# A change to a kernel

A Trainium2 kernel in raw Bass. Each change is traced through the code before it is run; then its result is given, and at the end why.

## The inputs

From the reference program:

~~~python
kernel_name = 'mk_gnn_ffn_d2_gnn_r16_1f936d'
~~~

The reference program's inputs, by name, type and shape:

~~~text
x: float32 [625, 512]
src: int32 [20000]
dst: int32 [20000]
L0_gnn_W_conv: float32 [512, 128]
L0_gnn_b_conv: float32 [128]
L0_gnn_W_lin: float32 [128, 512]
L0_gnn_b_lin: float32 [512]
L0_ffn_Wa: float32 [3, 160, 160]
L0_ffn_ba: float32 [3, 160]
L0_ffn_Ws: float32 [3, 160, 160]
L0_ffn_bs: float32 [3, 160]
L1_gnn_W: float32 [3, 512, 512]
L1_gnn_b: float32 [3, 512]
L1_ffn_Wr: float32 [15, 512]
L1_ffn_br: float32 [15]
L1_ffn_W1: float32 [16, 512, 2048]
L1_ffn_b1: float32 [16, 2048]
L1_ffn_W2: float32 [16, 2048, 512]
L1_ffn_b2: float32 [16, 512]
~~~

## The kernel

This version passes the check below. Parts that the changes do not touch are left out, as marked.

~~~python
from contextlib import ExitStack
import numpy as np
import concourse.bass as bass
from concourse import mybir
F32 = mybir.dt.float32
BF16 = mybir.dt.bfloat16
F16 = mybir.dt.float16
I32 = mybir.dt.int32
U32 = mybir.dt.uint32
ALU = mybir.AluOpType
ACT = mybir.ActivationFunctionType
AX = mybir.AxisListType
N_NODES, DIM, N_EDGES = 625, 512, 20000
NCH = 5
NC = N_NODES // NCH
KD = DIM // 128
HALF = (N_NODES + 1) // 2
NPAD = 2 * HALF
HALVES = ((0, HALF), (HALF, N_NODES))
EPS = 1e-5
RING = 4
GROUP = RING * NC
EG = N_EDGES // GROUP
LAST = NC + 2
SW = NPAD + 2
DW = NC + 1
ACT_D = 3
GE = 160
GM, GT = 128, GE - 128
CASES = 4
NT = CASES + 1
NF = 5
RESULT = 100
FCOLS = 108
CHANGED = 162
NE, HID = 16, 2048
MH = HID // 128
SA, SB_ = 64, 32
ROWS = SA + SB_
FIXED = 4
LARGE = 10
MORE = (N_NODES - 1) // SA
MAX_PAIRS = NE // 2 + -(-MORE // 2)
TAB = 2 * MAX_PAIRS
ROUND = 12582912.0
EMPTY = 8192.0
def build(nc, x, src, dst, Wconv, bconv, Wlin, blin, Wa, ba, Ws, bs, Wg, bg, Wr, br, W1, b1, W2, b2, out):
    ctx = ExitStack()
    with ctx:
        ctx.enter_context(nc.allow_non_contiguous_dma(reason="small bias columns"))
        def sb(name, shape, dt=F32):
            return ctx.enter_context(nc.sbuf_tensor(name, shape, dt))
        def sem(name):
            return ctx.enter_context(nc.semaphore(name))
        w1_sb = [sb(f"w1_{b}", [128, KD, HID]) for b in range(2)]
        w2_sb = [sb(f"w2_{b}", [128, MH, DIM]) for b in range(2)]
        xs = sb("xs", [128, NCH, DIM])
        xn = sb("xn", [128, NCH, DIM])
        XT = sb("XT", [128, 4 * NPAD])
        H = sb("H", [128, NCH * DIM])
        FB = sb("FB", [128, 4 * NPAD])
        C = sb("C", [128, NCH, NPAD])
        G = sb("G", [128, KD * DIM])
# ... lines 64 to 89 left out
        P = ctx.enter_context(nc.psum_tensor("P", [128, 8, 512], F32))
        x_dram = nc.dram_tensor("normed_rows", [N_NODES, DIM], F32, kind="Internal").ap()
# ... lines 92 to 96 left out
        S = H[:, 0:RING * SW // 2].bitcast(BF16).rearrange("p (r n) -> p r n", r=RING)
        D = H[:, RING * SW // 2:RING * (SW + DW) // 2].bitcast(BF16).rearrange("p (r n) -> p r n", r=RING)
# ... lines 99 to 118 left out
        y3T = H[:, 2 * N_NODES:3 * N_NODES]
        stats2 = H[:, 2000:2000 + NCH * 12].rearrange("p (c s v) -> p c s v", c=NCH, s=2)
        feat = FB[0:NC, 0:NCH * GT].rearrange("p (c f) -> p c f", c=NCH)
        w3_T = G[:, 1792:1792 + NT * GT].rearrange("p (t n) -> p t n", t=NT)
        agg0 = H[:, 0:N_NODES]
        def ffn_features(layer, t):
            if t < CASES:
                return (FB if layer else XT)[:, t * N_NODES:(t + 1) * N_NODES]
            return H[:, layer * N_NODES:(layer + 1) * N_NODES]
        def ffn_group(g):
            layer, h, t = g // (2 * NT), g // NT % 2, g % NT
            return (layer, t) + HALVES[h]
        bg2_b = FB[:, 0:DIM]
        fold = FB[:, DIM:DIM + 16]
        lgT = FB[:, 640:640 + N_NODES]
        wr_nat = XT[0:15, 1280:1280 + DIM]
        h_sb = H[:, 0:3 * DIM].rearrange("p (t n) -> p t n", t=3)
        xT = [H[:, 1536 + b * KD * SA:1536 + (b + 1) * KD * SA].rearrange("p (k s) -> p k s", k=KD) for b in range(2)]
        xTB = H[:, 2048:2048 + KD * SB_].rearrange("p (k s) -> p k s", k=KD)
        hT = FB[:, 0:MH * SA].rearrange("p (m s) -> p m s", m=MH)
        hTB = FB[:, MH * SA:MH * ROWS].rearrange("p (m s) -> p m s", m=MH)
        y_sb = [xs[:, NCH - 1, b * 256:(b + 1) * 256] for b in range(2)]
        y_sbB = H[:, 2176:2304]
        sel = XT[:, 2048:2048 + NCH * SA].rearrange("p (c s) -> p c s", c=NCH)
        x_row = xn[:, NCH - 1, 0:256]
        x_rowB = xn[0:2 * SB_, NCH - 1, 256:512]
        w2_two = XT[:, 0:HID].rearrange("p (m n) -> p m n", m=4)
        maps = C[:, :, :].rearrange("p c n -> p (c n)")[:, HID:NCH * NPAD]
        in_tile, tok_tile = (maps[:, i * 140:i * 140 + (TAB + 2) * NCH].rearrange("p (t c) -> p t c", c=NCH) for i in range(2))
        slots = maps[:, 280:280 + NCH * SA].rearrange("p (c s) -> p c s", c=NCH)
        slotsB = maps[:, 600:600 + NCH * SB_].rearrange("p (c s) -> p c s", c=NCH)
        rows_f = maps[:, 760:760 + 3 * (TAB + 2)].rearrange("p (a t) -> p a t", a=3)
        rows_i = maps[:, 850:850 + 3 * (TAB + 2)].bitcast(I32).rearrange("p (a t) -> p a t", a=3)
        row_in, row_inB, row_outB, *row_out = (maps[:, 940 + i:941 + i].bitcast(I32) for i in range(5))
        row_inB = row_inB[0:2 * SB_, :]
        row_one = maps[:, 945:946].bitcast(I32)
        row_one_f = maps[:, 946:947]
        half_ofB = maps[:, 950:951]
        spos = maps[:, 955:955 + NCH]
        b1_nat = H[0:2 * NE, 0:HID // 2]
        b1T = FB[:, 1536:1536 + NE * (MH + 1)].rearrange("p (e m) -> p e m", e=NE)
        b1T_flat = FB[:, 1536:1536 + NE * (MH + 1)]
        bT = [FB[:, 1824 + b * (MH + 1):1824 + (b + 1) * (MH + 1)] for b in range(2)]
        w1_two = [G[:, 0:HID]] + [a[:, :, :].rearrange("p c n -> p (c n)")[:, 0:HID] for a in (C, xs, xn)]
        b2_rows = FB[:, 1900:1900 + DIM]
        part, half_of, quarter_of, part_t = (small[:, 756 + i:757 + i] for i in range(4))
        token = small[:, 721:721 + NCH]
        def sv(at, *dims):
            n = int(np.prod(dims))
            v = small[:, at:at + n]
            names = " ".join(f"d{i}" for i in range(len(dims)))
            if len(dims) > 1:
                v = v.rearrange(f"p ({names}) -> p {names}", **{f"d{i}": d for i, d in enumerate(dims)})
            return v
        leaf = sv(150, NCH, NE)
        keys = sv(716, NCH)
        oh16 = small[:, 230:230 + NCH * NE // 2].bitcast(BF16).rearrange("p (c e) -> p c e", e=NE)
        s_edges, s_x, s_wconv, s_blin, s_cols = (sem(n) for n in ("edges_in", "x_in", "wconv_in", "blin_in", "cols_in"))
        s_wlin, s_ffnw, s_win, s_gw, s_bg2 = (sem(n) for n in ("wlin_in", "ffnw_in", "win_in", "gnnw_in", "bg2_in"))
        s_w1 = [[sem(f"w1_in{b}_{j}") for j in range(2)] for b in range(2)]
        s_w2_two = sem("w2_in_tile2_quarter")
        s_w1_two, s_w2_end, s_w1q = sem("w1_in_tiles2_5"), sem("w2_in_end"), sem("tile0_w1_block_used")
        s_w2 = [[sem(f"w2_in{b}_{h}") for h in range(2)] for b in range(2)]
        s_iota, s_ident, s_rev, s_ones, s_loops, s_winz = (sem(n) for n in
            ("iota_ready", "ident_ready", "rev_ready", "ones_ready", "loops_ready", "win_cleared"))
        s_pool = sem("pool_chain")
        s_wz = sem("ffn_weights_cleared")
        s_dve = sem("dve_chain")
        s_var, s_std, s_ln = sem("var_ready"), sem("std_ready"), sem("layernorm_ready")
        s_tp, s_tpc = sem("transposed"), sem("transposed_copied")
        s_h0, s_h0c = sem("h0_ready"), sem("h0_copied")
        s_onehot, s_used, s_dhot = ([sem(f"{name}{t}") for t in range(NCH)] for name in ("onehot_ready", "onehot_used", "target_steps_ready"))
        s_er, s_mm, s_ecol, s_mmrow, s_range = (sem(n) for n in ("edge_floats", "group_min_max", "edge_columns", "min_max_rows", "ranges_ready"))
        s_stepi, s_unstep = sem("step_places"), sem("unstep_ready")
        s_blk, s_ahead = sem("block_counted"), sem("feature_columns_ready")
        s_cast = sem("edge_columns_copied")
        s_sq, s_deg, s_ct, s_turned, s_A = (sem(n) for n in
            ("sqrt_degree_ready", "degree_ready", "block_copied", "block_turned", "adjacency_ready"))
        s_agg0, s_agg0c, s_lin, s_x1 = sem("agg0_ready"), sem("agg0_copied"), sem("lin_ready"), sem("x1_ready")
        s_feat, s_fT, s_fTc, s_wmid, s_wmidc = (sem(n) for n in ("feat_ready", "featT", "featT_copied", "wmid_T", "wmid_copied"))
        s_fm, s_fd, s_fa, s_y3 = sem("ffn_mm"), sem("ffn_dve_copied"), sem("ffn_act_copied"), sem("ffn_out_ready")
        s_fz = sem("features_cleared")
        s_sel, s_selx, s_row1, s_idx1 = (sem(n) for n in ("tile0_selector_ready", "tile1_selector_ready", "tile1_tokens", "tile1_rows_known"))
        s_y3c, s_wint = sem("ffn_out_copied"), sem("win_tail_copied")
        s_xsum = sem("x1_plus_norm")
        s_gh, s_ghc, s_ga, s_gac, s_x3 = (sem(n) for n in ("gnn_h", "gnn_h_copied", "gnn_agg", "gnn_agg_copied", "x3_ready"))
        s_lg, s_oh, s_rank, s_table = (sem(n) for n in ("logits", "onehot16", "ranks", "table_ready"))
        s_wrz, s_fold, s_lgT, s_lgc = (sem(n) for n in ("router_cleared", "fold_ready", "logits_by_feature", "logits_copied"))
        s_b2, s_b1, s_b1T, s_b1Tc = (sem(n) for n in
            ("b2_in", "b1_in", "b1_transposed", "b1_copied"))
        s_b2z, s_xst, s_ost, s_slots, s_rows, s_idx = (sem(n) for n in
            ("b2_cleared", "normed_stored", "x3_stored", "slots_ready", "slot_rows", "row_numbers"))
        s_xr, s_xrB, s_rowB = sem("tile_rows_in"), sem("more_rows_in"), sem("more_cleared")
        s_yst, s_ystB = [sem(f"tile_out_stored{b}") for b in range(2)], sem("more_out_stored")
        s_ycpB, s_rin, s_held, s_yfree = sem("more_out_copied"), sem("row_numbers_picked"), sem("gpsimd_held"), sem("tile_out_free")
        s_xrow, s_xrowc = sem("tile0_rows"), sem("tile0_rows_copied")
        s_xT, s_xTc = sem("tile_transposed"), sem("tile_copied")
        s_h, s_hc, s_hT, s_gelu, s_l2 = (sem(n) for n in ("hidden_bank", "hidden_copied", "hidden_transposed", "gelu_done", "expert_out"))
        s_bTc, s_ycp, s_w1u = sem("tile_bias_copied"), sem("y_copied"), sem("w1_rows_used")
        s_xTB, s_xTBc, s_hB, s_hBc, s_hTB, s_geluB = (sem(n) for n in ("more_transposed",
            "more_copied", "more_hidden", "more_hidden_copied", "more_hidden_transposed", "more_gelu"))
        block = ctx.enter_context(nc.Block())
        ALL_CHUNKS = ((0, NCH),)
        LAST_CHUNKS = ((0, 3), (3, 4), (4, 5))
        def rows16(n):
            return ((0, n // 16 * 16), (n // 16 * 16, n))
        n_ffnw = [0]
        @block.sync
        def _(sp):
            for i, e in enumerate((src, dst)):
                sp.dma_start(ei[:, i, :], e.rearrange("(g e) -> g e", e=GROUP)).then_inc(s_edges, 16)
            xv = x.rearrange("(c p) d -> p c d", p=NC)
            for a, b in rows16(NC):
                sp.dma_start(xs[a:b, :, :], xv[a:b]).then_inc(s_x, 16)
            sp.dma_start(wconv, Wconv.rearrange("(k p) n -> p k n", p=128)).then_inc(s_wconv, 16)
            sp.wait_ge(s_wz, 1)
            sp.dma_start(bconv_c[:, :], bconv.rearrange("(p a) -> p a", a=1)).then_inc(s_cols, 16)
            for l in range(2):
                sp.dma_start(bg_c[:, l, :], bg[l, :].rearrange("(k p) -> p k", p=128)).then_inc(s_cols, 16)
            sp.dma_start(br_b[0:NC, :], br.rearrange("(a n) -> a n", a=1).to_broadcast([NC, 15])).then_inc(s_cols, 16)
            for q, (w, b) in enumerate(((Wa, ba), (Ws, bs))):
                loads = [(wnat[:, q, :], w[1, 0:GM, 0:GM]),
                         (wnat[:, 2, 2 * q * GT:2 * (q + 1) * GT].rearrange("p (s n) -> p s n", s=2),
# ... lines 242 to 265 left out
            for b in range(2):
# ... lines 267 to 269 left out
                for h in range(2):
                    sp.dma_start(w2_sb[b][:, 8 * h:8 * h + 8, :],
                                 W2[b, h * HID // 2:(h + 1) * HID // 2, :].rearrange("(p m) n -> p m n", p=128)).then_inc(s_w2[b][h], 16)
            sp.wait_ge(s_blk, NCH)
# ... lines 274 to 284 left out
            def w1_block(e, k):
                j, r = k // 2, k % 2
                return W1[e, j * 256:(j + 1) * 256, :].rearrange("(p r) n -> p r n", r=2)[:, r, :]
            def first_of_two(k):
                sp.dma_start(w1_two[k], w1_block(2, k)).then_inc(s_w1_two, 16)
            first_of_two(0)
            sp.wait_ge(s_b2z, 1)
# ... lines 292 to 295 left out
                    sp.dma_start(out[c * NC + a:c * NC + b, :], xs[a:b, c, :]).then_inc(s_ost, 16)
                sp.wait_ge(s_ln, 3 * NCH + c + 1)
                for a, b in rows16(NC):
                    sp.dma_start(x_dram[c * NC + a:c * NC + b, :], xn[a:b, c, :]).then_inc(s_xst, 16)
            sp.wait_ge(s_ga, 4 * KD + NCH)
            sp.dma_start(b1_nat, b1.rearrange("e (h n) -> (e h) n", h=2)).then_inc(s_b1, 16)
            first_of_two(1)
            sp.wait_ge(s_ost, 16 * 2 * NCH)
            first_of_two(2)
            sp.wait_ge(s_lgT, 2)
            sp.dma_start(w2_two, W2[2, 0:HID // 2, :].rearrange("(p m) n -> p m n", p=128)[:, 0:4, :]).then_inc(s_w2_two, 16)
            sp.wait_ge(s_xst, 16 * 2 * NCH)
            sp.wait_ge(s_xrow, 1)
            first_of_two(3)
            for k in range(KD):
                if k < KD - 1:
                    sp.wait_ge(s_w1q, k + 1)
                else:
                    sp.wait_ge(s_h, 2)
                sp.dma_start(w1_sb[0][:, k, :], w1_block(3, k)).then_inc(s_w1[0][k // 2], 16)
            sp.wait_ge(s_table, 1)
            load_end = sp.value_load(npairs_t[0:1, 1:2], min_val=NE // 2 - 2, max_val=MAX_PAIRS - 2)
            def expert(i):
                return sp.value_load(tab[0:1, bass.ds(i, 1)], min_val=0, max_val=NE - 1)
            e = expert(4)
            for k in range(KD):
                j, r = k // 2, k % 2
                if k < KD - 1:
                    sp.wait_ge(s_w1q, KD - 1 + k + 1)
                else:
                    sp.wait_ge(s_h, 4)
                sp.dma_start(w1_sb[1][:, k, :], W1[bass.ds(e, 1), j * 256:(j + 1) * 256, :].rearrange("a (p r) n -> p (a r) n", r=2)[:, r, :]).then_inc(s_w1[1][j], 16)
            for q in range(1, 4):
                h, r = q // 2, q % 2
                sp.wait_ge(s_l2, q + 1)
                sp.dma_start(w2_sb[0][:, 4 * q:4 * q + 4, :],
                             W2[2, h * HID // 2:(h + 1) * HID // 2, :].rearrange("(p m) n -> p m n", p=128)[:, 4 * r:4 * r + 4, :]).then_inc(s_w2[0][h], 16)
            def half_used(j, user):
                if j == 0:
                    sp.wait_ge(s_w1u, user)
                else:
                    sp.wait_ge(s_h, 2 * user + 2)
            def load_w1(i, b, user):
                e = expert(i)
                for j in range(2):
                    half_used(j, user)
                    sp.dma_start(w1_sb[b][:, 2 * j:2 * j + 2, :],
                                 W1[bass.ds(e, 1), j * 256:(j + 1) * 256, :].rearrange("a (p r) n -> p (a r) n", r=2)).then_inc(s_w1[b][j], 16)
            def load_w1_five():
                e = expert(5)
                for k in range(KD):
                    j, r = k // 2, k % 2
                    half_used(j, 2)
                    sp.dma_start(w1_two[k], W1[bass.ds(e, 1), j * 256:(j + 1) * 256, :].rearrange("a (p r) n -> p (a r) n", r=2)[:, r, :]).then_inc(s_w1_two, 16)
            def load_w2(i, b, end=False):
                e = expert(i)
                for h in range(2):
                    w = W2[bass.ds(e, 1), h * HID // 2:(h + 1) * HID // 2, :].rearrange("a (p m) n -> p (a m) n", p=128)
                    sp.wait_ge(s_l2, 4 * (i - 2) + 2 * h + 2)
                    if end and h == 1:
                        sp.dma_start(w2_sb[b][:, 8:12, :], w[:, 0:4, :]).then_inc(s_w2[b][1], 16)
                        sp.dma_start(w2_sb[b][:, 12:16, :], w[:, 4:8, :]).then_inc(s_w2_end, 16)
                    else:
                        sp.dma_start(w2_sb[b][:, 8 * h:8 * h + 8, :], w).then_inc(s_w2[b][h], 16)
            load_w2(3, 1)
            load_w1_five()
            load_w2(4, 0)
            load_w1(6, 0, user=3)
            load_w2(5, 1)
            load_w1(7, 1, user=4)
            load_w2(6, 0)
            load_w2(7, 1)
            with sp.Fori(3, load_end) as p:
                for b in range(2):
                    load_w1(2 * p + b + 2, b, user=2 * p + b)
                    load_w2(2 * p + b + 2, b)
            for b in range(2):
                load_w1(2 * load_end + b + 2, b, user=2 * load_end + b)
                load_w2(2 * load_end + b + 2, b, end=(b == 1))
        @block.gpsimd
        def _(pool):
            n = [0]
            def link(ins):
                n[0] += 1
                ins.then_inc(s_pool, 1)
                pool.wait_ge(s_pool, n[0])
            nc.gpsimd.iota(iota_i[:, :], pattern=[[1, NPAD]], base=0, channel_multiplier=0).then_inc(s_iota, 1)
            nc.gpsimd.iota(part_i, pattern=[[0, 1]], base=0, channel_multiplier=1)
            nc.gpsimd.iota(rev_i, pattern=[[0, NCH * 4], [-1, 16]], base=16, channel_multiplier=0).then_inc(s_rev, 1)
            nc.gpsimd.memset(wnat[:, 4, :], 0.0)
            nc.gpsimd.memset(b3_c[:, :], 0.0)
            nc.gpsimd.memset(w3_T, 0.0).then_inc(s_wz, 1)
            nc.gpsimd.memset(wr_T[:, :, :], 0.0).then_inc(s_wrz, 1)
            link(nc.gpsimd.memset(ident[:, :], 0.0))
            nc.gpsimd.affine_select(out=ident[:, :], in_=ident[:, :], compare_op=ALU.not_equal, fill=1.0, base=0,
                                    pattern=[[-1, 128]], channel_multiplier=1).then_inc(s_ident, 1)
            nc.gpsimd.iota(step_i, pattern=[[2 * NC, NCH], [2, DW]], base=-1, channel_multiplier=0).then_inc(s_stepi, 1)
            nc.gpsimd.memset(ones[:, :], 1.0).then_inc(s_ones, 1)
            link(nc.gpsimd.memset(ones16[:, :], 1.0))
            nc.gpsimd.affine_select(out=tri16[:, :], in_=ones16[:, :], compare_op=ALU.is_gt, fill=0.0, base=0,
                                    pattern=[[1, 128]], channel_multiplier=-1).then_inc(s_ones, 1)
            nc.gpsimd.memset(S[:, :, NPAD:SW], 1.0).then_inc(s_ones, 1)
            link(nc.gpsimd.memset(loops[:, :], 0.0))
            nc.gpsimd.affine_select(out=ident16, in_=ident16, compare_op=ALU.not_equal, fill=1.0, base=0,
                                    pattern=[[-1, NC]], channel_multiplier=1)
            link(nc.gpsimd.memset(step16, 2.0))
            nc.gpsimd.affine_select(out=step16, in_=step16, compare_op=ALU.is_ge, fill=0.0, base=0,
                                    pattern=[[-1, DW]], channel_multiplier=1).then_inc(s_loops, 1)
            link(nc.gpsimd.memset(unstep, 0.0))
            link(nc.gpsimd.affine_select(out=unstep, in_=unstep, compare_op=ALU.not_equal, fill=0.5, base=0,
                                         pattern=[[-1, NC]], channel_multiplier=1))
            nc.gpsimd.affine_select(out=unstep, in_=unstep, compare_op=ALU.not_equal, fill=-0.5, base=-1,
                                    pattern=[[-1, NC]], channel_multiplier=1).then_inc(s_unstep, 1)
            nc.gpsimd.memset(G[:, 1024:1024 + 4 * GE], 0.0).then_inc(s_winz, 1)
            pool.wait_ge(s_turned, NCH)
            nc.gpsimd.memset(feat, 0.0).then_inc(s_fz, 1)
            pool.wait_ge(s_ahead, 1)
            pool.wait_ge(s_feat, 1)
            for c in range(NCH):
                nc.gpsimd.tensor_scalar(xn[0:NC, c, FCOLS:DIM], xs[0:NC, c, FCOLS:DIM], mv[0:NC, c, 0:1], rstd[0:NC, c:c + 1],
                                        ALU.subtract, ALU.mult).then_inc(s_ln, 1)
            pool.wait_ge(s_ln, 2 * NCH)
            nc.gpsimd.tensor_tensor(xs[0:NC, :, :], xs[0:NC, :, :], xn[0:NC, :, :], ALU.add).then_inc(s_xsum, 1)
            pool.wait_ge(s_gh, NCH * 3)
            nc.gpsimd.memset(b2_rows, 0.0).then_inc(s_b2z, 1)
            def hold(sem, value):
                pool.wait_ge(sem, value)
                pool.sem_inc(s_held, 1)
            def pick(to, which, i, count):
                nc.gpsimd.tensor_copy(to, rows_i[0:to.shape[0], which, bass.ds(i, 1)]).then_inc(s_rin, 1)
                hold(s_rin, count)
            def gather(i, count):
                pick(row_in, 0, i, count)
                nc.gpsimd.indirect_dma_start(out=x_row, out_offset=None, in_=x_dram.rearrange("t (g n) -> (t g) n", g=2),
                                             in_offset=bass.IndirectOffsetOnAxis(ap=row_in, axis=0),
                                             bounds_check=2 * N_NODES - 1, oob_is_err=False).then_inc(s_xr, 16)
            def scatter(p, b, count):
                i = 2 * p + b
                if not (isinstance(p, int) and p == 0):
                    hold(s_yst[b], 16 * p)
                pool.sem_inc(s_yfree, 1)
                pick(row_out[b], 0, i, count)
                hold(s_ycp, i + 2)
                nc.gpsimd.indirect_dma_start(out=out.rearrange("t (g n) -> (t g) n", g=2),
                                             out_offset=bass.IndirectOffsetOnAxis(ap=row_out[b], axis=0), in_=y_sb[b], in_offset=None,
                                             bounds_check=2 * N_NODES - 1, oob_is_err=False, compute_op=ALU.add).then_inc(s_yst[b], 16)
# ... lines 442 to 457 left out
            def move_rows(p, b):
                i = 2 * p + b
                hold(s_xT, i + 2)
                gather(i + 2, 2 * i + 3)
                scatter(p, b, 2 * i + 4)
                if isinstance(p, int) and i == LARGE:
                    pool.wait_ge(s_ycpB, 1)
                    nc.gpsimd.indirect_dma_start(out=out.rearrange("t (g n) -> (t g) n", g=4),
                                                 out_offset=bass.IndirectOffsetOnAxis(ap=row_outB, axis=0), in_=y_sbB, in_offset=None,
                                                 bounds_check=4 * N_NODES - 1, oob_is_err=False, compute_op=ALU.add).then_inc(s_ystB, 16)
# ... lines 468 to 483 left out
        def _(act):
            batch_no = [0]
            def sqrt_var(batches=ALL_CHUNKS):
                for first, end in batches:
                    batch_no[0] += 1
                    act.wait_ge(s_var, batch_no[0])
                    nc.scalar.activation(rstd[0:NC, first:end], rstd[0:NC, first:end], ACT.Sqrt).then_inc(s_std, 1)
            tp_no = [0]
            def copy_chunk(c, bank):
                tp_no[0] += 1
                act.wait_ge(s_tp, tp_no[0])
                nc.scalar.activation(XTn[:, :, c * NC:(c + 1) * NC], P[:, bank, 0:KD * NC].rearrange("p (k n) -> p k n", k=KD),
                                     ACT.Copy).then_inc(s_tpc, 1)
            def copy_transposed(bank=0):
                for c in range(NCH):
                    copy_chunk(c, bank + c)
            act.wait_ge(s_ones, 3)
            nc.scalar.activation(rstd[0:1, 0:1], ones[0:1, 0:1], ACT.Sqrt)
            act.wait_ge(s_rev, 1)
            nc.scalar.activation(part, part_i, ACT.Copy)
            nc.scalar.activation(rev[:, :, :].rearrange("p c n -> p (c n)"), rev_i[:, 0:NCH * 64], ACT.Copy)
            act.wait_ge(s_stepi, 1)
            nc.scalar.activation(step_at.rearrange("p t n -> p (t n)"), step_i, ACT.Copy, scale=0.5).then_inc(s_cast, 1)
            act.wait_ge(s_ecol, 1)
            nc.scalar.activation(ef[0:NC, :, :, 0:EG], P[0:NC, 6, 0:2 * RING * EG].rearrange("p (s j g) -> p s j g", s=2, j=RING),
                                 ACT.Copy).then_inc(s_cast, 1)
            act.wait_ge(s_cast, 2)
            act.wait_ge(s_range, 1)
            def groups(t):
                length = act.value_load(ranges[0:1, 1, t:t + 1], min_val=1, max_val=EG)
                return (act.value_load(ranges[0:1, 0, t:t + 1], min_val=0, max_val=EG - 1) if t else 0), length
            def target_onehots(t, of):
                lo_g, length = of
                with act.Fori(0, length) as u:
                    for j in range(ACT_D):
                        act.wait_ge(s_used[t], u * RING + j + 1)
                        nc.scalar.activation(D[0:NC, j, :], step_at[0:NC, t, :], ACT.Sign, bias=ef[0:NC, 1, j, bass.ds(lo_g + u, 1)],
                                             scale=-1.0).then_inc(s_dhot[t], 1)
            def root_degree(t):
                act.wait_ge(s_deg, t + 1)
                if t >= 2:
                    act.wait_ge(s_A, t - 1)
                nc.scalar.activation(disr[t % 2], P[0:NC, 2 * (t % 3) + 1, 128:128 + DW], ACT.Sqrt, bias=ones[0:NC, 0:1]).then_inc(s_sq, 1)
            of = groups(0)
            target_onehots(0, of)
            of = groups(1)
            def copy_block(t):
                b0 = 2 * (t % 3)
                act.wait_ge(s_blk, t + 1)
                if t >= 2:
                    act.wait_ge(s_turned, t - 1)
                nc.scalar.activation(ct[t % 2][:, 0:GROUP], P[0:DW, b0, 0:GROUP], ACT.Copy)
                nc.scalar.activation(ct[t % 2][:, GROUP:GROUP + LAST], P[0:DW, b0 + 1, 0:LAST], ACT.Copy).then_inc(s_ct, 1)
            copy_block(0)
            act.wait_ge(s_wmid, 1)
            nc.scalar.activation(wmid[:, 0:4, :], P[:, 6, :].rearrange("p (b n) -> p b n", b=4), ACT.Copy).then_inc(s_wmidc, 1)
            nc.scalar.activation(wmid[:, 4, :], P[:, 7, 128:256], ACT.Copy).then_inc(s_wmidc, 1)
            act.wait_ge(s_wrz, 1)
            nc.scalar.activation(wr_T[:, :, 0:15], P[:, 7, 0:KD * 15].rearrange("p (k o) -> p k o", k=KD), ACT.Copy).then_inc(s_wmidc, 1)
            sqrt_var()
            copy_chunk(0, 4)
            copy_chunk(1, 5)
            target_onehots(1, of)
            copy_chunk(2, 6)
            for t in range(1, NCH):
                if t < NCH - 1:
                    target_onehots(t + 1, groups(t + 1))
                root_degree(t - 1)
                copy_block(t)
                if t == 4:
                    copy_chunk(3, 6)
            root_degree(NCH - 1)
            def scaled_h0(c):
                act.wait_ge(s_A, c + 1)
                act.wait_ge(s_h0, max(1, c - 1))
                nc.scalar.activation(h0[0:NC, c, :], P[0:NC, 7, c * 128:(c + 1) * 128] if c < 3 else P[0:NC, c + 1, 0:128],
                                     ACT.Copy, scale=dis_c[0:NC, c:c + 1]).then_inc(s_h0c, 1)
            for c in range(3):
                scaled_h0(c)
            copy_chunk(4, 6)
            for c in range(3, NCH):
                scaled_h0(c)
            act.wait_ge(s_cols, 16 * 4)
            for i, (a, b) in enumerate(HALVES):
                act.wait_ge(s_agg0, i + 1)
                nc.scalar.activation(agg0[:, a:b], P[:, 2 + i, 0:b - a], ACT.Identity, bias=bconv_c[:, 0:1]).then_inc(s_agg0c, 1)
            sqrt_var()
            act.wait_ge(s_ffnw, n_ffnw[0])
            for g in range(1, 4 * NT, 2):
                layer, t, a, b = ffn_group(g)
                act.wait_ge(s_fm, g + 1)
                nc.scalar.activation(ffn_features(layer, t)[:, a:b], P[:, g % 8, 0:b - a], ACT.Relu,
                                     bias=(bf_c[:, t:t + 1] if layer else 0.0)).then_inc(s_fa, 1)
            for h, (a, b) in enumerate(HALVES):
                act.wait_ge(s_y3, h + 1)
                nc.scalar.activation(y3T[:, a:b], P[:, 4 + h, 0:b - a], ACT.Identity, bias=b3_c[:, 0:1]).then_inc(s_y3c, 1)
            sqrt_var()
            copy_transposed()
            for l in range(2):
                for g in range(2 * KD):
                    m, (a, b) = g // 2, HALVES[g % 2]
                    act.wait_ge(s_ga, l * (2 * KD) + g + 1)
                    nc.scalar.activation(XTn[:, m, a:b], P[:, (5 + g) % 8, 0:b - a], ACT.Relu,
                                         bias=bg_c[:, l, m:m + 1]).then_inc(s_gac, 1)
            sqrt_var(LAST_CHUNKS[0:2])
            for c in range(4):
                copy_chunk(c, 2 + c)
            sqrt_var(LAST_CHUNKS[2:3])
            act.wait_ge(s_lgT, 1)
            nc.scalar.activation(lgT[:, 0:4 * NC], P[:, 7, 0:4 * NC], ACT.Copy).then_inc(s_lgc, 1)
            copy_chunk(4, 6)
            nc.scalar.activation(rstd[0:1, 0:1], ones[0:1, 0:1], ACT.Gelu)
            act.sem_inc(s_ycp, 1)
            act.wait_ge(s_ost, 16 * 2 * NCH)
            act.wait_ge(s_b1T, 1)
            nc.scalar.activation(b1T[:, :, 0:MH].rearrange("p e (q r) -> p e q r", r=8),
                                 P[:, 5, 0:256].rearrange("p (r e q) -> p e q r", r=8, q=2), ACT.Copy)
            nc.scalar.activation(b1T[:, :, MH], ident[:, 0:NE], ACT.Copy).then_inc(s_b1Tc, 1)
            act.wait_ge(s_b1Tc, 1)
            nc.scalar.activation(bT[0], b1T[:, 0, :], ACT.Copy).then_inc(s_bTc, 1)
            for t in range(2):
                act.wait_ge(s_h, t + 1)
                nc.scalar.activation(h_sb[:, t, :].rearrange("p (r n) -> p r n", r=4), P[:, t, :].rearrange("p (n r) -> p r n", r=4), ACT.Copy).then_inc(s_hc, 1)
            def tile_out(p, b):
                i = 2 * p + b
                more = isinstance(p, int) and i == LARGE
                act.wait_ge(s_bTc, i + 1)
                for rd in range(2):
                    act.wait_ge(s_hT, 2 * i + rd + 1)
                    for j in range(8):
                        m, c = 8 * rd + j, 2 * (j % 4) + j // 4
                        g = nc.scalar.activation(hT[:, m, :], P[:, 3 + rd, c * SA:(c + 1) * SA], ACT.Gelu, bias=bT[b][:, m:m + 1])
# ... lines 616 to 642 left out
        def _(pe):
            def keep_warm(n, data, bank=7, width=DIM):
                for _ in range(n):
                    nc.tensor.matmul(P[:, bank, 0:width], ident[0:NC, :], data, start=True, stop=True)
# ... lines 647 to 664 left out
            def count_block(t):
# ... lines 666 to 681 left out
                for i in range(2):
                    mm = nc.tensor.matmul(P[0:DW, b0 + i, 0:2], step16[0:NC, :], loops[0:NC, 0:2], start=False, stop=True, skip_group_check=True)
                    if i == 0 and t < NCH - 1:
                        mm.then_inc(s_used[t + 1], RING)
                mm.then_inc(s_blk, 1)
            def turn_block(t):
                b0 = 2 * (t % 3)
                pe.wait_ge(s_ct, t + 1)
                pe.wait_ge(s_unstep, 1)
                nc.tensor.matmul(P[0:NC, b0 + 1, 0:NC], ct[t % 2][:, 4 * NC:5 * NC], unstep[0:DW, :], start=True, stop=True)
                deg = ct[t % 2][:, GROUP + LAST - 1:GROUP + LAST]
                nc.tensor.matmul(P[0:NC, b0 + 1, 128:128 + NC], deg.to_broadcast([DW, NC]), unstep[0:DW, :], start=True, stop=True)
                nc.tensor.matmul(P[0:NC, b0 + 1, 128 + NC:128 + DW], unstep[0:DW, :], deg, start=True, stop=True).then_inc(s_deg, 1)
                for m in range(4):
                    tr = nc.tensor.matmul(P[0:NC, b0, m * NC:(m + 1) * NC], ct[t % 2][:, m * NC:(m + 1) * NC], unstep[0:DW, :], start=True, stop=True)
                tr.then_inc(s_turned, 1)
            def transpose_chunk(c, bank):
                for k in range(KD):
                    t = nc.tensor.transpose(P[:, bank, k * NC:(k + 1) * NC], xn[0:NC, c, k * 128:(k + 1) * 128], ident[0:NC, 0:NC])
                t.then_inc(s_tp, 1)
            def conv_chunk(c, bank, at):
                pe.wait_ge(s_tpc, c + 1)
                for k in range(KD):
                    mm = nc.tensor.matmul(P[0:NC, bank, at:at + 128], XTn[:, k, c * NC:(c + 1) * NC],
                                          wconv[:, k, :], start=(k == 0), stop=(k == KD - 1))
                if c >= 2:
                    mm.then_inc(s_h0, 1)
# ... lines 709 to 742 left out
            def transpose_norm(bank=0):
                ln_no[0] += 1
                for c in range(NCH):
                    pe.wait_ge(s_ln, (ln_no[0] - 1) * NCH + c + 1)
                    transpose_chunk(c, bank + c)
# ... lines 748 to 772 left out
            def bank_free(g):
                if g >= 8:
                    pe.wait_ge(evicted[g % 2], (g - 8) // 2 + 1)
                return g % 8
            def part(t):
                return slice(t * GT, (t + 1) * GT)
# ... lines 779 to 819 left out
            def gnn_h(l, first=False):
                pe.wait_ge(s_gw, 16 * (l + 1))
                for c in range(NCH):
                    if first:
                        pe.wait_ge(s_tpc, NCH + c + 1)
                    for k in range(KD):
                        if not first and c == 0 and k in (0, KD - 1):
                            pe.wait_ge(s_gac, l * (2 * KD) - (2 if k == 0 else 0))
                        mm = nc.tensor.matmul(P[0:NC, c, :], XTn[:, k, c * NC:(c + 1) * NC], Gw[:, k, :], start=(k == 0), stop=(k == KD - 1))
                    mm.then_inc(s_gh, 1)
# ... lines 830 to 847 left out
            def logits(bank, a, b):
                for k in range(KD):
                    mm = nc.tensor.matmul(P[32 * k:32 * (k + 1), bank, 0:b - a], wr_T[:, k, :], XTn[:, k, a:b], start=True, stop=True)
                mm.then_inc(s_lgT, 1)
            def logit_rows(c):
                return nc.tensor.matmul(P[0:NC, 1, c * 16:(c + 1) * 16], lgT[:, c * NC:(c + 1) * NC], fold, start=True, stop=True)
# ... lines 854 to 883 left out
            def turn_rows(i):
                for j in range(2):
                    t = nc.tensor.transpose(P[:, 6, 256 + j * 128:256 + (j + 1) * 128], x_row.rearrange("p (n r) -> p r n", r=2)[:, j, :], ident[:, :])
                t.then_inc(s_xT, 1)
# ... lines 888 to 906 left out
            def slot_tokens():
                pe.wait_ge(s_slots, 1)
                for which, n, at in ((0, SA, slots), (1, SB_, slotsB), (2, SB_, slotsB)):
                    for c in range(NCH):
                        for g in range(2 if which == 2 else 128 // n):
                            mm = nc.tensor.matmul(P[g * n:(g + 1) * n, 5, 256 + which * 32:256 + which * 32 + TAB + 2], at[0:NC, c, :],
                                                  tok_tile[0:NC, :, c], start=(c == 0), stop=(c == NCH - 1), skip_group_check=True)
                mm.then_inc(s_rows, 1)
            def first_layer(p, b):
                i = 2 * p + b
                more = isinstance(p, int) and i == LARGE
                early = isinstance(p, int) and i < 2
                pe.wait_ge(s_xTc, i + 1)
                static = isinstance(p, int) and p < 3
                own = not (static and i in (2, 5))
                buffer = (0, 1, None, 0, 1, None)[i] if static else b
                blocks = [w1_sb[buffer][:, k, :] for k in range(KD)] if own else w1_two
                w1a = [w.rearrange("p (h n g r) -> p h g n r", h=2, g=2, r=4) for w in blocks]
                def first_ready(j):
                    if not own:
                        pe.wait_ge(s_w1_two, 16 * KD * (1 if i == 2 else 2))
                    elif static:
                        pe.wait_ge(s_w1[buffer][j], {0: 16, 1: 16, 3: 48, 4: 48}[i])
                    else:
                        pe.wait_ge(s_w1[b][j], 16 * p + 16)
                def first_a(h, k):
                    for g in range(2):
                        mm = nc.tensor.matmul(P[g * SA:(g + 1) * SA, h, :], xT[b][:, k, :], w1a[k][:, h, g],
                                              start=(k == 0), stop=(k == KD - 1))
                    if k == KD - 1:
                        mm.then_inc(s_h, 1)
                    elif h == 1 and early:
                        mm.then_inc(s_w1q, 1)
                    elif early and i == 1 and h == 0 and k == 2:
                        mm.then_inc(s_w1u, 1)
                    elif h == 1 and k == 1 and not more:
                        mm.then_inc(s_w1u, 1)
                def first_b(k):
                    for g in range(4):
                        mm = nc.tensor.matmul(P[g * SB_:(g + 1) * SB_, 2, :], xTB[:, k, :], w1a[k][:, g // 2, g % 2],
                                              start=(k == 0), stop=(k == KD - 1))
                    if k == KD - 1:
                        mm.then_inc(s_hB, 1)
                    elif k == 1:
                        mm.then_inc(s_w1u, 1)
                if more:
                    pe.wait_ge(s_xTBc, 1)
                for j in range(2):
                    first_ready(j)
                    ks = (2 * j, 2 * j + 1)
                    if early:
                        for k in ks:
                            for h in range(2):
                                first_a(h, k)
                        continue
                    for k in ks:
                        first_a(0, k)
                    if more and j == 1:
                        for k in ks:
                            first_b(k)
                    for k in ks:
                        first_a(1, k)
                    if more and j == 0:
                        for k in ks:
                            first_b(k)
            def tile(p, b, end=False):
                i = 2 * p + b
                more = isinstance(p, int) and i == LARGE
                first = isinstance(p, int) and i == 0
                second = isinstance(p, int) and i == 1
                def turn(to, h):
                    for j in range(4):
                        t = nc.tensor.transpose(P[:, to, j * 128:(j + 1) * 128], h_sb[:, h, j * 128:(j + 1) * 128], ident[:, :])
                    return t
                if not second:
                    first_layer(p, b)
                if first:
                    pe.wait_ge(s_xr, 16)
                    turn_rows(1)
                pe.wait_ge(s_hc, 2 * i + 1)
                turn(3, 0).then_inc(s_hT, 1)
                pe.wait_ge(s_bTc, i + 1)
                pe.wait_ge(s_ycp, i + 1)
                for g in range(2):
                    nc.tensor.matmul(P[g * SA:(g + 1) * SA, 7, 0:256], bT[b][:, MH:MH + 1].to_broadcast([128, SA]),
                                     b2_rows[:, g * 256:(g + 1) * 256], start=True, stop=False)
                if not (first or second or end):
                    pe.wait_ge(s_xr, 16 * i + 16)
                    turn_rows(i + 1)
                pe.wait_ge(s_hc, 2 * i + 2)
                turn(4, 1).then_inc(s_hT, 1)
                if first:
                    first_layer(0, 1)
                    slot_tokens()
                def second_a(q):
                    apart = isinstance(p, int) and i == 2
                    if apart and q == 0:
                        pe.wait_ge(s_w2_two, 16)
                    elif q % 2 == 0 or (apart and q == 1):
                        if b or first or q < 2:
                            pe.wait_ge(s_w2[b][q // 2], 16 * (p + 1))
                        else:
                            pe.wait_ge(s_w2[0][1], 16 * (p + 2))
                    elif end and q == 3:
                        pe.wait_ge(s_w2_end, 16)
                    pe.wait_ge(s_gelu, 4 * i + q + 1)
                    for m in range(4 * q, 4 * q + 4):
                        for g in range(2):
                            w2 = w2_two[:, m] if apart and q == 0 else w2_sb[b][:, m]
                            mm = nc.tensor.matmul(P[g * SA:(g + 1) * SA, 7, 0:256], hT[:, m, :], w2[:, g * 256:(g + 1) * 256],
                                                  start=False, stop=(m == MH - 1))
                    if not more:
                        mm.then_inc(s_l2, 1)
                def second_b(q):
                    pe.wait_ge(s_geluB, q + 1)
                    if q == 0:
                        for g in range(4):
                            nc.tensor.matmul(P[g * SB_:(g + 1) * SB_, 5, 0:128], bT[b][:, MH:MH + 1].to_broadcast([128, SB_]),
                                             b2_rows[:, g * 128:(g + 1) * 128], start=True, stop=False)
                    for m in range(4 * q, 4 * q + 4):
                        for g in range(4):
                            mm = nc.tensor.matmul(P[g * SB_:(g + 1) * SB_, 5, 0:128], hTB[:, m, :], w2_sb[b][:, m, g * 128:(g + 1) * 128],
                                                  start=False, stop=(m == MH - 1))
                    mm.then_inc(s_l2, 1)
                second_a(0)
                if more:
                    pe.wait_ge(s_hBc, 1)
                    turn(0, 2).then_inc(s_hTB, 1)
                    second_a(1)
                    second_a(2)
                    second_b(0)
                    second_b(1)
                    second_a(3)
                    second_b(2)
                    second_b(3)
                    return
                for q in range(1, 4):
                    if second and q == 3:
                        pe.wait_ge(s_xr, 32)
                        turn_rows(2)
                    second_a(q)
            for p in range(3):
                for b in range(2):
                    tile(p, b)
            pe.wait_ge(s_table, 1)
            last = pe.value_load(npairs_t[0:1, 0:1], min_val=NE // 2 - 1, max_val=MAX_PAIRS - 1)
            with pe.Fori(3, LARGE // 2) as p:
                for b in range(2):
                    tile(p, b)
            pe.wait_ge(s_xrB, 16)
            for r in range(2):
                t = nc.tensor.transpose(P[:, 2, r * 2 * SB_:(r + 1) * 2 * SB_], x_rowB.rearrange("p (n r) -> p r n", r=2)[:, r, :],
                                        ident[0:2 * SB_, 0:2 * SB_])
            t.then_inc(s_xTB, 1)
            for b in range(2):
                tile(LARGE // 2, b)
            with pe.Fori(LARGE // 2 + 1, last) as p:
                for b in range(2):
                    tile(p, b)
            for b in range(2):
                tile(last, b, end=(b == 1))
        @block.vector
        def _(dve):
            n = [0]
            def link(ins):
                n[0] += 1
                ins.then_inc(s_dve, 1)
                dve.wait_ge(s_dve, n[0])
            tt, ts, stt = nc.vector.tensor_tensor, nc.vector.tensor_scalar, nc.vector.scalar_tensor_tensor
# ... lines 1076 to 1105 left out
            def groups(t):
                length = dve.value_load(ranges[0:1, 1, t:t + 1], min_val=1, max_val=EG)
                return (dve.value_load(ranges[0:1, 0, t:t + 1], min_val=0, max_val=EG - 1) if t else 0), length
            def onehots(t, of):
                lo_g, length = of
                with dve.Fori(0, length) as u:
                    for j in range(RING):
                        dve.wait_ge(s_used[t], u * RING + j + 1)
                        hot = ts(S[0:NC, j, 0:NPAD], iota[0:NC, :], ef[0:NC, 0, j, bass.ds(lo_g + u, 1)], None, ALU.is_equal)
                        if j >= ACT_D:
                            hot = ts(D[0:NC, j, :], step_at[0:NC, t, :], ef[0:NC, 1, j, bass.ds(lo_g + u, 1)], 2.0, ALU.is_lt, ALU.mult)
                        hot.then_inc(s_onehot[t], 1)
            def into_c(t):
                b0, cols = 2 * (t % 3), slice(t * NC, (t + 1) * NC)
                dve.wait_ge(s_sq, t + 1)
                link(nc.vector.reciprocal(disr[t % 2], disr[t % 2]))
                nc.vector.tensor_copy(dis_c[0:NC, t:t + 1], disr[t % 2][:, NC:DW])
                dve.wait_ge(s_turned, t + 1)
                tt(C[0:NC, 0:4, cols], P[0:NC, b0, 0:4 * NC].rearrange("p (m n) -> p m n", m=4),
                   disr[t % 2][:, 0:NC].unsqueeze(1).to_broadcast([NC, 4, NC]), ALU.mult)
                tt(C[0:NC, 4, cols], P[0:NC, b0 + 1, 0:NC], disr[t % 2][:, 0:NC], ALU.mult).then_inc(s_A, 1)
            batch_no = [0]
            def norm(chunk_ready=None, batches=ALL_CHUNKS, ahead=0, halves=False):
                for first, end in batches:
                    for c in range(first, end):
                        if chunk_ready:
                            chunk_ready(c)
                        last = nc.vector.bn_stats(stats2[0:NC, c, 0, :] if halves else stats[0:NC, c, :], xs[0:NC, c, 0:CHANGED if halves else DIM])
                    link(last)
                    for c in range(first, end):
                        last = nc.vector.bn_aggr(mv[0:NC, c, :], stats2[0:NC, c].rearrange("p s v -> p (s v)") if halves else stats[0:NC, c, :])
                    link(last)
                    ts(rstd[0:NC, first:end], mv[0:NC, first:end, 1], EPS, None, ALU.add).then_inc(s_var, 1)
                    batch_no[0] += 1
                    dve.wait_ge(s_std, batch_no[0])
                    link(nc.vector.reciprocal(rstd[0:NC, first:end], rstd[0:NC, first:end]))
                    if ahead:
                        for c in range(first, end):
                            last = ts(xn[0:NC, c, 0:ahead], xs[0:NC, c, 0:ahead], mv[0:NC, c, 0:1], rstd[0:NC, c:c + 1], ALU.subtract, ALU.mult)
                        link(last)
                        dve.sem_inc(s_ahead, 1)
                        continue
                    for c in range(first, end):
                        ts(xn[0:NC, c, :], xs[0:NC, c, :], mv[0:NC, c, 0:1], rstd[0:NC, c:c + 1], ALU.subtract, ALU.mult).then_inc(s_ln, 1)
            of = groups(0)
# ... lines 1151 to 1166 left out
            def x1_chunk(c):
                dve.wait_ge(s_lin, c + 1)
                tt(xs[0:NC, c, :], xs[0:NC, c, :], P[0:NC, c, :], ALU.add).then_inc(s_x1, 1)
                dve.wait_ge(s_x1, c + 1)
# ... lines 1171 to 1233 left out
            def x3_chunk(c):
                dve.wait_ge(s_ga, 4 * KD + c + 1)
                link(tt(xn[0:NC, c, :], P[0:NC, (5 + c) % 8, :], bg2_b[0:NC, :], ALU.add))
                stt(xs[0:NC, c, :], xn[0:NC, c, :], 0.0, xs[0:NC, c, :], ALU.max, ALU.add).then_inc(s_x3, 1)
                dve.wait_ge(s_x3, c + 1)
# ... lines 1239 to 1285 left out
            def copy_inputs(i, b):
                dve.wait_ge(s_xT, i + 1)
                nc.vector.tensor_copy(xT[b].rearrange("p (g j) s -> p j g s", g=2),
                                      P[:, 6, 256:512].rearrange("p (j g s) -> p j g s", j=2, g=2)).then_inc(s_xTc, 1)
# ... lines 1290 to 1334 left out
            def number_rows():
# ... lines 1336 to 1351 left out
                for which, per, of in ((0, 2.0, half_of), (1, 4.0, quarter_of), (2, 2.0, half_ofB)):
# ... lines 1353 to 1356 left out
                    ts(rows_i[0:rows, which, :], rows_f[0:rows, which, :], of[0:rows, :], None, ALU.add).then_inc(s_idx, 1)
            def tile_copies(p, b, end=False):
                i = 2 * p + b
                if isinstance(p, int) and i == 0:
                    number_rows()
                    return
                e = dve.value_load(tab[0:1, bass.ds(i, 1)], min_val=0, max_val=NE - 1)
                for t in range(2):
                    dve.wait_ge(s_h, 2 * i + t + 1)
                    nc.vector.tensor_copy(h_sb[:, t, :].rearrange("p (r n) -> p r n", r=4), P[:, t, :].rearrange("p (n r) -> p r n", r=4)).then_inc(s_hc, 1)
                    if t == 0:
                        nc.vector.tensor_copy(bT[b], b1T_flat[:, bass.ds(e * (MH + 1), MH + 1)]).then_inc(s_bTc, 1)
                if isinstance(p, int) and i == LARGE:
                    dve.wait_ge(s_hB, 1)
                    nc.vector.tensor_copy(h_sb[:, 2, :].rearrange("p (r n) -> p r n", r=4), P[:, 2, :].rearrange("p (n r) -> p r n", r=4)).then_inc(s_hBc, 1)
                if not end:
                    copy_inputs(i + 1, 1 - b)
            for b in range(2):
# ... lines 1375 to 1386 left out
            for b in range(2):
                tile_copies(last, b, end=(b == 1))
_INS = ["x", "src", "dst", "L0_gnn_W_conv", "L0_gnn_b_conv", "L0_gnn_W_lin", "L0_gnn_b_lin", "L0_ffn_Wa", "L0_ffn_ba",
        "L0_ffn_Ws", "L0_ffn_bs", "L1_gnn_W", "L1_gnn_b", "L1_ffn_Wr", "L1_ffn_br", "L1_ffn_W1", "L1_ffn_b1",
        "L1_ffn_W2", "L1_ffn_b2"]
def kernel(**inputs):
# ... lines 1393 to 1398 left out
    for name in _INS:
        a = _np.ascontiguousarray(inputs[name])
        arrays[f"in_{name}"] = a
        args.append(nc.dram_tensor(f"in_{name}", a.shape, _mybir.dt.from_np(a.dtype), kind="ExternalInput").ap())
    args.append(nc.dram_tensor("out_0", (N_NODES, DIM), _mybir.dt.float32, kind="ExternalOutput").ap())
# ... lines 1404 to 1407 left out
~~~

## The check

Each version is built for the chip and then run in the instruction-level simulator with its race detector on. The run must end, and the outputs must be finite and agree with the reference within bounds. A version can fail by a data race, a semaphore race, a deadlock, NaN or inf, wrong values, a read of memory that it has not written, or a refusal by the build. The simulator fills memory that was never written with NaN and refuses most reads of bytes that still belong to an earlier tile.

## Change 1, to the kernel above

~~~diff
--- before.py
+++ after.py
@@ -177,7 +177,7 @@
         s_wlin, s_ffnw, s_win, s_gw, s_bg2 = (sem(n) for n in ("wlin_in", "ffnw_in", "win_in", "gnnw_in", "bg2_in"))
         s_w1 = [[sem(f"w1_in{b}_{j}") for j in range(2)] for b in range(2)]
         s_w2_two = sem("w2_in_tile2_quarter")
-        s_w1_two, s_w2_end, s_w1q = sem("w1_in_tiles2_5"), sem("w2_in_end"), sem("tile0_w1_block_used")
+        s_w1_two, s_w2_end, s_w1q = sem("w1_in_tiles2_5"), [sem(f"w2_in_end{k}") for k in range(2)], sem("tile0_w1_block_used")
         s_w2 = [[sem(f"w2_in{b}_{h}") for h in range(2)] for b in range(2)]
         s_iota, s_ident, s_rev, s_ones, s_loops, s_winz = (sem(n) for n in
             ("iota_ready", "ident_ready", "rev_ready", "ones_ready", "loops_ready", "win_cleared"))
@@ -354,7 +354,8 @@
                     sp.wait_ge(s_l2, 4 * (i - 2) + 2 * h + 2)
                     if end and h == 1:
                         sp.dma_start(w2_sb[b][:, 8:12, :], w[:, 0:4, :]).then_inc(s_w2[b][1], 16)
-                        sp.dma_start(w2_sb[b][:, 12:16, :], w[:, 4:8, :]).then_inc(s_w2_end, 16)
+                        for k in range(2):
+                            sp.dma_start(w2_sb[b][:, 12 + 2 * k:14 + 2 * k, :], w[:, 4 + 2 * k:6 + 2 * k, :]).then_inc(s_w2_end[k], 16)
                     else:
                         sp.dma_start(w2_sb[b][:, 8 * h:8 * h + 8, :], w).then_inc(s_w2[b][h], 16)
             load_w2(3, 1)
@@ -548,10 +549,12 @@
             for t in range(1, NCH):
                 if t < NCH - 1:
                     target_onehots(t + 1, groups(t + 1))
-                root_degree(t - 1)
-                copy_block(t)
-                if t == 4:
-                    copy_chunk(3, 6)
+                if t < NCH - 1:
+                    root_degree(t - 1)
+                    copy_block(t)
+            copy_block(NCH - 1)
+            root_degree(NCH - 2)
+            copy_chunk(3, 6)
             root_degree(NCH - 1)
             def scaled_h0(c):
                 act.wait_ge(s_A, c + 1)
@@ -1008,9 +1011,11 @@
                         else:
                             pe.wait_ge(s_w2[0][1], 16 * (p + 2))
                     elif end and q == 3:
-                        pe.wait_ge(s_w2_end, 16)
+                        pe.wait_ge(s_w2_end[0], 16)
                     pe.wait_ge(s_gelu, 4 * i + q + 1)
                     for m in range(4 * q, 4 * q + 4):
+                        if end and m == 14:
+                            pe.wait_ge(s_w2_end[1], 16)
                         for g in range(2):
                             w2 = w2_two[:, m] if apart and q == 0 else w2_sb[b][:, m]
                             mm = nc.tensor.matmul(P[g * SA:(g + 1) * SA, 7, 0:256], hT[:, m, :], w2[:, g * 256:(g + 1) * 256],
~~~

### Trace

1. The hunks, in order.
 - Hunk 1: `s_w2_end` turns from one semaphore into a list of two, `w2_in_end0` and `w2_in_end1`.
 - Hunk 2: in `load_w2(..., end=True)`, the DMA into `w2_sb[b][:, 12:16, :]` becomes two DMAs, into blocks 12:14 and 14:16, one semaphore each.
 - Hunk 3: on ScalarE, the t = 4 trip changes from `root_degree(3)`, `copy_block(4)`, `copy_chunk(3, 6)` to `copy_block(4)`, `root_degree(3)`, `copy_chunk(3, 6)`. It touches `ct[0]`, `disr[1]`, PSUM banks 1, 2, 3 and 6, and `s_ct`, `s_sq`, `s_tpc`.
 - Hunk 4: on TensorE, `second_a(3)` of the end tile waits on `s_w2_end[0]`, and on `s_w2_end[1]` before m = 14.

2. Semaphore budget. The printed declarations give 31 up to `s_dve`, 53 after the three lists of five, 98 at `s_table`, 134 at `s_w1u` and 140 at `s_geluB`. The change makes 141. The Trainium skill's overview gives 256 per NeuronCore, of which some are reserved.

3. DMA shapes. `w` is `[128, 8, 512]` after its rearrange. k = 0 copies `w[:, 4:6, :]` into 12:14; k = 1 copies `w[:, 6:8, :]` into 14:16. Both sides are `[128, 2, 512]` fp32. Block 8 + j takes w block j in the unsplit form of the load, and 12 takes 4, 13 takes 5, 14 takes 6, 15 takes 7 here, so the mapping holds. The name `k` is local to `load_w2` and no later line of that function reads another `k`.

4. Could the new DMAs overwrite blocks still in use? The wait `sp.wait_ge(s_l2, 4 * (i - 2) + 2 * h + 2)` with h = 1 is `4 * (i - 2) + 4`, so all four quarters of tile i - 2, the previous user of buffer b, have been counted. Each quarter's increment sits on its last matmul, and the tensor-engine page of the Trainium skill states that matmuls complete in program order. Both DMAs are issued after that wait, and their destinations are disjoint from each other and from 8:12.

5. Do the reader's waits cover each block? In the end tile, b = 1 and `p` is a register value, so `apart` and `first` are false. For q = 2 the wait is `s_w2[1][1]` at `16 * (p + 1)`, fed by the DMA into 8:12 as before. For q = 3, `q % 2 == 0` is false and `apart` is false, so `elif end and q == 3` is reached: `s_w2_end[0] >= 16` precedes m = 12 and 13. At m = 14 the wait `s_w2_end[1] >= 16` comes before both g matmuls, and m = 15 follows it in order. Each semaphore has one DMA for its whole life. The DMA page warns that two DMAs in flight on one semaphore can meet a wait early; separate semaphores keep clear of that. A semaphore wait in the middle of the bank 7 accumulation group changes no written bits.

6. Are there end tiles or end loads that disagree? The loader calls `load_w2(2 * load_end + b + 2, b, end=(b == 1))` and TensorE calls `tile(last, b, end=(b == 1))`. The loaded ranges, `MAX_PAIRS - 2` against `MAX_PAIRS - 1`, put the last loaded pair at `load_end + 1`, which matches `last`. The end load is issued once, so 16 on each semaphore is reachable and is the only value waited for.

7. Hunk 3, `copy_block(4)` first: can it deadlock? It waits for `s_blk >= 5` and `s_turned >= 3`. Most of `count_block` is left out, and so is the VectorE order around `into_c`. The printed waits still restrict it. ScalarE runs `target_onehots(4)` in the t = 3 trip before `copy_block(3)`. Its loop waits on `s_used[4]`: u = 0 needs 1, 2, 3 (given by `mm.then_inc(s_used[t + 1], RING)` of block 3), u = 1 needs 5, 6, 7, and so on. Those later counts come from TensorE consuming block 4's groups. `turn_block(3)` needs `s_ct >= 4`, which ScalarE gives only after that loop. For ordinary lengths above one, then, TensorE's program must hold `count_block(4)` before `turn_block(3)`.

8. The same argument on VectorE: block 4 needs `onehots(4, ...)`, while `into_c(3)` waits for `s_turned >= 4`, which follows `turn_block(3)`. So `onehots(4)` precedes `into_c(3)` in that queue. `s_blk = 5` therefore cannot need `s_sq = 4`, the count of the delayed `root_degree(3)`. For `s_turned >= 3`, `turn_block(2)` needs `s_ct = 3`, given in the t = 2 trip. The cycle suspected here does not form.

9. Does `copy_block(4)` overwrite `ct[0]` too soon? Its earlier content is block 2's, read by `turn_block(2)`. The condition `act.wait_ge(s_turned, t - 1)` is 3 at t = 4, and `tr.then_inc(s_turned, 1)` is on the last matmul of that turn. The earlier matmuls, including the `deg` ones, complete before it. That access is ordered without `root_degree(3)`.

10. Bank use of the swapped pair. Block 4 has `b0 = 2 * (4 % 3) = 2`, so the copy reads banks 2 and 3 after `s_blk = 5`. `turn_block(3)` may run at the same time, in banks 0 and 1. `into_c(2)` may read banks 4 and 5. Bank 3's earlier reader `root_degree(1)` is earlier on ScalarE, before `into_c(1)`. The guard that holds block 4's counting behind `into_c(1)` is in left-out lines, unchanged. Those counting writes already precede this copy.

11. `s_ct = 5` now comes before `root_degree(3)`. Can `turn_block(4)` harm what that reads? The turn writes banks 2 and 3; `root_degree(3)` reads `P[0:NC, 1, 128:254]`. No overlap. Bank 1 is also read by `into_c(3)`, after `s_sq >= 4`, so a later writer of bank 1 already has to wait for `s_A >= 4`, which implies the delayed root. For `disr[1]`, `root_degree(3)` waits for `s_A >= 2`, covering `into_c(1)`, its previous reader.

12. Knock-on through `s_turned >= 5`: GpSimd then clears `feat` in `FB`. Where `disr` lives is left out. If `disr[1]` lay there, `into_c(3)`, which reads it after `s_sq`, would already be unordered with that clear, because `turn_block(4)` never waits for `s_A = 4` in its printed body. The move adds no new dependency on the clear.

13. `copy_chunk(3, 6)` keeps `tp_no` 4 and `s_tpc` 4, still before `root_degree(4)`. The s_sq counts stay in order: 3, then 4 from `root_degree(3)`, then 5. `root_degree(3)` itself waits for `s_deg >= 4`, from `turn_block(3)`, which has `s_ct = 4` from the t = 3 trip. The t = 1 to 3 trips are unchanged, and `root_degree(4)` is called once.

14. Weighing. No fault was found. The riskiest new access is `copy_block(4)` writing `ct[0]` before `root_degree(3)`; `act.wait_ge(s_turned, t - 1)` closes it, and the static order in steps 7 and 8 closes the deadlock question. The split load is closed by one semaphore per DMA and the wait at `m == 14`. Some doubt remains in the left-out TensorE lines. The forecast is that the version passes.

Verdict before the run: it passes the check (chance of passing: 92 in 100).

### Result

The version passed the check.

## Why change 1 passed

A near version failed with a semaphore race:

~~~text
SemaphoreRace: PE (I-3997) waits for semaphore $116 w2_in_end >= 16, which can be met by SP (I-667) (incremented it to 16) and also by SP (I-672) (incremented it to 32): on hardware the wait may pass after either.
~~~

From that version to this one:

~~~diff
--- before.py
+++ after.py
@@ -178,5 +178,5 @@
         s_w1 = [[sem(f"w1_in{b}_{j}") for j in range(2)] for b in range(2)]
         s_w2_two = sem("w2_in_tile2_quarter")
-        s_w1_two, s_w2_end, s_w1q = sem("w1_in_tiles2_5"), sem("w2_in_end"), sem("tile0_w1_block_used")
+        s_w1_two, s_w2_end, s_w1q = sem("w1_in_tiles2_5"), [sem(f"w2_in_end{k}") for k in range(2)], sem("tile0_w1_block_used")
         s_w2 = [[sem(f"w2_in{b}_{h}") for h in range(2)] for b in range(2)]
         s_iota, s_ident, s_rev, s_ones, s_loops, s_winz = (sem(n) for n in
@@ -355,6 +355,6 @@
                     if end and h == 1:
                         sp.dma_start(w2_sb[b][:, 8:12, :], w[:, 0:4, :]).then_inc(s_w2[b][1], 16)
-                        for m in (4, 6):
-                            sp.dma_start(w2_sb[b][:, 8 + m:10 + m, :], w[:, m:m + 2, :]).then_inc(s_w2_end, 16)
+                        for k in range(2):
+                            sp.dma_start(w2_sb[b][:, 12 + 2 * k:14 + 2 * k, :], w[:, 4 + 2 * k:6 + 2 * k, :]).then_inc(s_w2_end[k], 16)
                     else:
                         sp.dma_start(w2_sb[b][:, 8 * h:8 * h + 8, :], w).then_inc(s_w2[b][h], 16)
@@ -1012,9 +1012,9 @@
                             pe.wait_ge(s_w2[0][1], 16 * (p + 2))
                     elif end and q == 3:
-                        pe.wait_ge(s_w2_end, 16)
+                        pe.wait_ge(s_w2_end[0], 16)
                     pe.wait_ge(s_gelu, 4 * i + q + 1)
                     for m in range(4 * q, 4 * q + 4):
                         if end and m == 14:
-                            pe.wait_ge(s_w2_end, 32)
+                            pe.wait_ge(s_w2_end[1], 16)
                         for g in range(2):
                             w2 = w2_two[:, m] if apart and q == 0 else w2_sb[b][:, m]
~~~

The place that could most easily break is the final W2 load, where one DMA becomes two in flight together. The rule is in the DMA skill page: each DMA adds 16 as up to 16 engines finish independently, so two DMAs sharing a semaphore can fill a count before the first has landed. The near version used `then_inc(s_w2_end, 16)` for both pieces, with waits of 16 and 32. Its message names the wait `w2_in_end >= 16`, which I-667 (to 16) and I-672 (to 32) can both meet, so blocks 12 and 13 might be read before they have landed.

Here `.then_inc(s_w2_end[k], 16)` gives each piece its own semaphore. `pe.wait_ge(s_w2_end[0], 16)` precedes m = 12, and `pe.wait_ge(s_w2_end[1], 16)` precedes m = 14. Each count has a single producer, issued once.

The ScalarE reorder holds separately. `copy_block(4)` overwrites `ct[0]` only after `act.wait_ge(s_turned, t - 1)`, which is 3, block 2's turn. Block 4's count is waited for by `s_blk >= 5`, and `turn_block(4)` writes banks 2 and 3 while `root_degree(3)` reads bank 1. The near version's listed differences do not include that reorder.

On a chip. No chip run of this version is shown, and a pass in the simulator leaves that open.

The trace in hindsight. The forecast was right. Step 5 decided it, with step 3 for the block mapping: one DMA per semaphore, waits before m = 12 and m = 14. The semaphore tally of 141, the `s_l2` bound, the `s_used[4]` values 1, 2, 3 then 5, 6, 7, and the bank numbers all recount. Steps 7, 8, 10 and 12 rested partly on left-out lines: the order of `count_block` and `turn_block` on TensorE, the bank guard, and where `disr` lives. The pass settles for the simulator that no deadlock or race arises from them. Step 6 inferred from value ranges that `load_end + 1` matches `last`; the run is consistent with that.

To carry over. When one DMA is split so that its consumer can start on the first piece, check that each in-flight piece that is waited for by itself has its own completion semaphore and that a wait on it stands before the first read of that piece. Staged counts of 16 and 32 on one semaphore do not separate two DMAs in flight.
